# A change to a kernel

A Trainium2 kernel in raw Bass. Each change is traced through the code before it is run; then its result is given, and at the end why.

## The inputs

From the reference program:

~~~python
kernel_name = 'mk_adaln_ffn_d1_seqx_r4_737d5c'
~~~

The reference program's inputs, by name, type and shape:

~~~text
x: float32 [8, 256, 512]
cond_2048: float32 [8, 512]
L0_cond_W_emb: float32 [512, 1024]
L0_cond_b_emb: float32 [1024]
L0_cond_g_norm: float32 [512]
L0_cond_W_qkv: float32 [512, 1536]
L0_cond_g_q: float32 [32]
L0_cond_g_k: float32 [32]
L0_cond_W_out: float32 [512, 512]
L0_ffn_down_w: float32 [512, 256]
L0_ffn_down_b: float32 [256]
L0_ffn_up_w: float32 [256, 512]
L0_ffn_up_b: float32 [512]
L0_ffn_router_w: float32 [512, 8]
L0_ffn_router_b: float32 [8]
L0_ffn_shared_w1: float32 [256, 256]
L0_ffn_shared_b1: float32 [256]
L0_ffn_shared_w2: float32 [256, 256]
L0_ffn_shared_b2: float32 [256]
L0_ffn_core_w: float32 [512, 512]
L0_ffn_core_b: float32 [512]
L0_ffn_e0_w1: float32 [256, 256]
L0_ffn_e0_b1: float32 [256]
L0_ffn_e0_w2: float32 [256, 256]
L0_ffn_e0_b2: float32 [256]
L0_ffn_e1_w1: float32 [256, 512]
L0_ffn_e1_b1: float32 [512]
L0_ffn_e1_w2: float32 [512, 256]
L0_ffn_e1_b2: float32 [256]
L0_ffn_e2_w1: float32 [256, 768]
L0_ffn_e2_b1: float32 [768]
L0_ffn_e2_w2: float32 [768, 256]
L0_ffn_e2_b2: float32 [256]
L0_ffn_e3_w1: float32 [256, 1024]
L0_ffn_e3_b1: float32 [1024]
L0_ffn_e3_w2: float32 [1024, 256]
L0_ffn_e3_b2: float32 [256]
L0_ffn_e4_w1: float32 [256, 256]
L0_ffn_e4_b1: float32 [256]
L0_ffn_e4_w2: float32 [256, 256]
L0_ffn_e4_b2: float32 [256]
L0_ffn_e5_w1: float32 [256, 512]
L0_ffn_e5_b1: float32 [512]
L0_ffn_e5_w2: float32 [512, 256]
L0_ffn_e5_b2: float32 [256]
L0_ffn_e6_w1: float32 [256, 768]
L0_ffn_e6_b1: float32 [768]
L0_ffn_e6_w2: float32 [768, 256]
L0_ffn_e6_b2: float32 [256]
L0_ffn_e7_w1: float32 [256, 1024]
L0_ffn_e7_b1: float32 [1024]
L0_ffn_e7_w2: float32 [1024, 256]
L0_ffn_e7_b2: float32 [256]
~~~

## The kernel

This version passes the check below. Parts that the changes do not touch are left out, as marked.

~~~python
from contextlib import ExitStack
import concourse.bass as bass
from concourse import mybir
ALU = mybir.AluOpType
ACT = mybir.ActivationFunctionType
AX = mybir.AxisListType
F32 = mybir.dt.float32
F32R = mybir.dt.float32r
BF16 = mybir.dt.bfloat16
I32 = mybir.dt.int32
U32 = mybir.dt.uint32
P = 128
HID = [256, 512, 768, 1024, 256, 512, 768, 1024]
HEADS = 16
# ... lines 15 to 17 left out
class Sem:
    def __init__(self, sem):
        self.sem, self.count = sem, 0
    def inc(self, ins, by=1):
        ins.then_inc(self.sem, by)
        self.count += by
        return self.count
def adaln_moe_program(nc, a, out):
    x, cond = a["x"], a["cond"]
    NB, SEQ, D = x.shape
    L = a["down_w"].shape[1]
    E = len(HID)
    NT = NB * SEQ // P
    TB = SEQ // P
    KC = D // P
    LC = L // P
    DH = D // HEADS
    HG = 4
    LAG = 6
    NG = HEADS // HG
# ... lines 38 to 40 left out
    B0 = [sum(NBK[:e]) for e in range(E + 1)]
    NEB = B0[E]
    MAXB = max(NBK)
    ST = 2 * P
    REGION = NB * SEQ + ST
    MAXT = 2 * NB * SEQ // ST + E
    RING = 9
# ... lines 48 to 54 stand in the diff
    slots_dram = nc.dram_tensor("slots_scratch", [E * REGION, L], F32).ap()
    y_dram = nc.dram_tensor("y_scratch", [(MAXT + 1) * ST, L], F32).ap()
    ght_dram = nc.dram_tensor("ght_scratch", [P, NB, LC * SEQ], F32).ap()
    with ExitStack() as top:
        def sbt(name, shape, dt=F32, ctx=top):
            return ctx.enter_context(nc.sbuf_tensor(name, shape, dt))
        def sem(name):
            return top.enter_context(nc.semaphore(name))
        bank = {n: top.enter_context(nc.psum_tensor("ps_" + n, [P, 512], F32))
                for n in ("mm", "t0", "t1", "s0", "s1", "a0", "a1", "pv")}
        b_t, b_s, b_a = (bank["t0"], bank["t1"]), (bank["s0"], bank["s1"]), (bank["a0"], bank["a1"])
        b_mm, b_pv = bank["mm"], bank["pv"]
        resid = sbt("resid", [P, NT, D])
        ident = sbt("ident", [P, P])
        logits = sbt("logits", [P, NT, E])
        onehot = sbt("onehot", [P, 2, NT, E])
        slotf = sbt("slotf", [P, 2, NT])
# ... lines 72 to 74 left out
        slot_idx = sbt("slot_idx", [P, 2, NT], U32)
        gh_tok = sbt("gh_tok", [P, TB, L])
        before = sbt("before", [P, P], BF16)
# ... lines 78 to 91 left out
        def place(dve, b, ranks_at):
            def step(ins):
                dve.wait_ge(v_step.sem, v_step.inc(ins))
            dve.wait_ge(e_rank, b + 1)
            step(dve.tensor_tensor(rank[:], ranks_at[:, 0:TB * E].rearrange("p (t e) -> p t e", e=E),
                                   region0[:].unsqueeze(1).to_broadcast([P, TB, E]), ALU.add))
            tiles = slice(b * TB, (b + 1) * TB)
            for k in range(2):
                v_step.inc(dve.tensor_tensor(picked_slot[:, k, :, :], onehot[:, k, tiles, :], rank[:], ALU.mult))
# ... lines 101 to 112 left out
        with ExitStack() as ph:
            def sb(name, shape, dt=F32):
                return sbt(name, shape, dt, ph)
# ... lines 116 to 122 left out
            xs = sb("xs", [P, KC * SEQ])
            xt = pair("xt", [P, KC, SEQ])
            qkraw = sb("qkraw", [P, 4, D])
            sq = sb("sq", [P, 2, D])
            q_tok = sb("q_tok", [P, TB, HEADS, QW], F32R)
            k_tok = sb("k_tok", [P, TB, HEADS, QW], F32R)
            stacks = sb("stacks", [P, 8, 512], F32R)
            att = sb("att", [P, 4, 512])
            v_tok = sb("v_tok", [P, TB, HEADS, VW])
            o_tok = xs[:].rearrange("p (t d) -> p t d", d=D)
            top8 = sb("top8", [P, TB, 8])
# ... lines 134 to 142 stand in the diff
            rs_b = sb("rs_b", [P, 4 * HEADS])
            ssx = sb("ssx", [P, NT])
            rx = sb("rx", [P, NT])
            cond_row = sb("cond_row", [NB, D])
            condT = sb("condT", [P, KC, NB])
            bemb_col = sb("bemb_col", [P, 2 * KC])
            gnorm_col = sb("gnorm_col", [P, KC])
            aff_scale = sb("aff_scale", [P, KC, NB])
            aff_shift = sb("aff_shift", [P, KC, NB])
            gqk = sb("gqk", [P, DH])
            gk_b = sb("gk_b", [P, DH])
            down_bias = sb("down_bias", [P, L])
            router_bias = sb("router_bias", [P, E])
            oT = stacks[:, 0:2, :], stacks[:, 2:4, :]
            yT = stacks[:, 4:6, :], stacks[:, 6:8, :]
            gyT = oT
            o_f, y_f = att[:, 0:2, :], att[:, 2:4, :]
            gy_f = o_f
# ... lines 161 to 172 stand in the diff
            d_ght = sem("d_ght")
            p_const = sem("p_const")
            pc = Sem(p_const)
            v_wsplit, a_wsplit = Sem(sem("v_wsplit")), Sem(sem("a_wsplit"))
            a_ssx = sem("a_ssx")
            e_condT, e_ada = sem("e_condT"), sem("e_ada")
            v_condT, v_ada = sem("v_condT"), sem("v_ada")
            v_xs, e_xT, a_xaff, v_xT = sem("v_xs"), sem("e_xT"), sem("a_xaff"), sem("v_xT")
            e_qkv, a_mm = sem("e_qkv"), sem("a_mm")
# ... lines 182 to 188 stand in the diff
                sem("e_yT"), sem("v_y"), sem("a_yhi"), sem("v_ylo"), sem("a_gy"), sem("a_gyhi"), sem("v_gylo"))
            e_down, v_h, a_gh, e_router, v_logits = sem("e_down"), sem("v_h"), sem("a_gh"), sem("e_router"), sem("v_logits")
            d_yzero = sem("d_yzero")
            e_core, v_core, e_ghT, a_ghT = sem("e_core"), sem("v_core"), sem("e_ghT"), sem("a_ghT")
            parts = []
            wq_dram = a["w_qkv"].rearrange("(c p) n -> p c n", p=P)
            for c in range(KC):
                parts.append((wq_dram[:, c, :], [w[:, c, :] for w in w_qkv], 3 * D))
            for w, name in ((w_out, "w_out"), (w_core, "core_w"), (w_down, "down_w")):
                n = a[name].shape[1]
                dram = a[name].rearrange("(c p) n -> p c n", p=P)
                parts.append((dram, [t[:].rearrange("p c n -> p (c n)") for t in w], KC * n))
            NPART = len(parts)
            def stage_of(n):
                return stage[n % 2 if n < KC else 0]
# ... lines 204 to 210 stand in the diff
                sp.dma_start(resid[:, 0:TB, :], xt_dram[:, 0:TB, :]).then_inc(d_x[0], 16)
                with nc.allow_non_contiguous_dma(reason="columns of biases and gains"):
                    sp.dma_start(bemb_col[:], a["b_emb"].rearrange("(c p) -> p c", p=P)).then_inc(d_small, 16)
                    sp.dma_start(gnorm_col[:], a["g_norm"].rearrange("(c p) -> p c", p=P)).then_inc(d_small, 16)
                    sp.dma_start(w_router[:], a["router_w"].rearrange("(c p) n -> p c n", p=P)).then_inc(d_small, 16)
                    sp.dma_start(gqk[:], a["g_q"].partition_broadcast(P)).then_inc(d_small, 16)
                    sp.dma_start(gk_b[:], a["g_k"].partition_broadcast(P)).then_inc(d_small, 16)
# ... lines 218 to 250 left out
                sp.wait_ge(p_const, P_ZEROS)
                sp.dma_start(y_dram.rearrange("(n p) d -> p n d", p=P),
                             gh_tok[:, 0, :].unsqueeze(1).to_broadcast([P, (MAXT + 1) * ST // P, L])).then_inc(d_yzero, 16)
                for b in range(NB):
                    sp.wait_ge(a_ghT, b + 1)
                    sp.dma_start(ght_dram[:, b, :], ght).then_inc(d_ght, 16)
                sp.wait_ge(d_ght, 16 * NB)
                sp.wait_ge(d_yzero, 16)
            @block.gpsimd
            def _(pool):
                pc.inc(pool.memset(ident[:], 0.0))
# ... lines 262 to 271 stand in the diff
                                 allow_small_or_imprecise_dtypes=True))
                pc.inc(pool.memset(chosen_sum[:, 0, :], 0.0))
                assert pc.count == P_CONSTS
                pool.wait_ge(e_ada, KC)
                pc.inc(pool.memset(v_tok[:, :, :, DH:VW], 1.0))
                g_b = gqk[:].unsqueeze(1).to_broadcast([P, HEADS, DH])
                for b in range(NB):
                    for n in range(4):
                        pool.wait_ge(a_mm, 6 * b + n + 1)
                        if 4 * b + n >= 2:
                            pool.wait_ge(v_ss, 4 * b + n - 1)
                        if n == 1 and b >= 2:
                            pool.wait_ge(d_ght, 16 * (b - 1))
                        pool.tensor_tensor(sq[:, n % 2, :], qkraw[:, n, :], qkraw[:, n, :], ALU.mult).then_inc(p_sq, 1)
                        if n % 2 == 0:
                            if n == 0 and b == 0:
                                pool.wait_ge(v_ada, 2)
                            pool.wait_ge(p_sq, 4 * b + n + 1)
                            q = qkraw[:, n, :].rearrange("p (h d) -> p h d", d=DH)
                            pool.tensor_tensor(q, q, g_b, ALU.mult).then_inc(p_gq, 1)
                        if n == 1 and b >= 2:
                            scatter(pool, b - 2)
                scatter(pool, NB - 2)
            @block.scalar
            def _(act):
                def row_squares(b):
                    act.wait_ge(d_x[b], 16)
                    for t in range(TB):
                        i = b * TB + t
                        if i >= 8:
                            act.wait_ge(a_ssx, i - 7)
                        act.activation(stacks[:, i % 8, :], resid[:, i, :], ACT.Square,
                                       accum_out=ssx[:, i:i + 1]).then_inc(a_ssx, 1)
                def split_hi(n):
                    act.wait_ge(d_w[n % 2], 16 * (n // 2 + 1))
                    _, (hi, _), size = parts[n]
                    a_wsplit.inc(act.activation(hi, stage_of(n)[:, 0:size], ACT.Copy))
                def x_affine(b):
                    for c in range(KC):
                        src = (b_t[1], b_a[1])[c // 2][:, (c % 2) * SEQ:(c % 2 + 1) * SEQ]
                        if c % 2 == 0:
                            act.wait_ge(e_xT, 2 * b + c // 2 + 1)
                        if c == 0:
# ... lines 315 to 320 stand in the diff
                        act.activation(qkraw[:, n, :], b_mm[:], ACT.Copy).then_inc(a_mm, 1)
                    else:
                        act.activation(v_tok[:, n - 4, :, 0:DH], b_mm[:].rearrange("p (h d) -> p h d", d=DH),
                                       ACT.Copy).then_inc(a_mm, 1)
# ... lines 325 to 334 stand in the diff
                row_squares(0)
                for n in range(W_QKV_PARTS):
                    split_hi(n)
                row_squares(1)
                act.wait_ge(v_ada, 1)
                x_affine(0)
                act.wait_ge(v_wsplit.sem, W_QKV_PARTS)
# ... lines 342 to 349 left out
                act.wait_ge(p_const, P_VONES)
                copy_chunk(0, 4)
                copy_chunk(0, 5)
                q_hi(0, range(4))
                row_squares(4)
                row_squares(5)
                split_hi(W_CORE_PARTS)
# ... lines 357 to 362 stand in the diff
                        if s < HEADS and s % 2 == 0:
                            ev_T(b, s)
                        if s < HEADS and s % HG == HG - 1 and b + 1 < NB:
                            copy_chunk(b + 1, s // HG)
                        if s >= LAG:
                            exp(b, s - LAG)
                    for i in range(2):
                        act.wait_ge(e_oT, 2 * b + i + 1)
                        act.activation(o_f[:, i, :], b_t[i][:], ACT.Copy).then_inc(a_of, 1)
# ... lines 372 to 374 left out
                    for i in range(2):
                        act.wait_ge(v_y, 2 * b + i + 1)
                        act.activation(yT[0][:, i, :], y_f[:, i, :], ACT.Copy).then_inc(a_yhi, 1)
                    for i in range(2):
                        act.activation(gy_f[:, i, :], y_f[:, i, :], ACT.Gelu).then_inc(a_gy, 1)
                    for i in range(2):
                        act.wait_ge(a_gy, 2 * b + i + 1)
                        act.activation(gyT[0][:, i, :], gy_f[:, i, :], ACT.Copy).then_inc(a_gyhi, 1)
                    if b + 1 < NB:
                        q_hi(b + 1, (2, 3))
                        copy_chunk(b + 1, 5)
                    for t in range(TB):
                        act.wait_ge(v_h, 2 * b + t + 1)
# ... lines 388 to 393 stand in the diff
                    act.activation(ght, b_t[0][:], ACT.Copy).then_inc(a_ghT, 1)
            @block.vector
            def _(dve):
                def step(ins):
                    dve.wait_ge(v_step.sem, v_step.inc(ins))
                def rsqrt(dst, tmp, src, mean_over):
                    step(dve.tensor_scalar(src, src, 1.0 / mean_over, EPS, ALU.mult, ALU.add))
                    step(dve.tensor_single_scalar(tmp.bitcast(I32), src.bitcast(I32), 1, ALU.logical_shift_right))
                    step(dve.tensor_scalar(dst.bitcast(I32), tmp.bitcast(I32), -1, 0x5F3759DF, ALU.mult, ALU.add))
                    for _ in range(3):
                        step(dve.tensor_tensor(tmp, dst, dst, ALU.mult))
                        step(dve.scalar_tensor_tensor(out=tmp, in0=tmp, scalar=-0.5, in1=src, op0=ALU.mult, op1=ALU.mult))
                        step(dve.scalar_tensor_tensor(out=dst, in0=tmp, scalar=1.5, in1=dst, op0=ALU.add, op1=ALU.mult))
                def split_lo(n):
                    dve.wait_ge(a_wsplit.sem, n + 1)
                    _, (hi, lo), size = parts[n]
                    v_wsplit.inc(dve.tensor_tensor(lo, stage_of(n)[:, 0:size], hi.bitcast(F32), ALU.subtract))
                def scale_x(b):
                    for t in range(TB):
                        i = b * TB + t
                        dve.tensor_scalar(xs[:, t * D:(t + 1) * D], resid[:, i, :], rx[:, i:i + 1], None,
                                          ALU.mult).then_inc(v_xs, 1)
                def split_x(b):
# ... lines 417 to 420 left out
                    dve.tensor_tensor(lo, xs[:], hi.bitcast(F32), ALU.subtract).then_inc(v_xT, 1)
                def sum_squares(b, n):
                    dve.wait_ge(p_sq, 4 * b + n + 1)
                    dve.tensor_reduce(ss[:, n, :], sq[:, n % 2, :].rearrange("p (h d) -> p h d", d=DH),
                                      AX.X, ALU.add).then_inc(v_ss, 1)
                def head_norms(b):
                    dve.wait_ge(v_ss, 4 * (b + 1))
                    flat = lambda t: t[:].rearrange("p n h -> p (n h)")
                    rsqrt(flat(rs), rs_b[:], flat(ss), DH)
                    dve.wait_ge(p_gq, 2 * (b + 1))
                def normalise(b, ns):
                    for n in ns:
                        q = qkraw[:, n, :].rearrange("p (h d) -> p h d", d=DH)
                        dve.tensor_tensor(q, q, rs[:, n, :].unsqueeze(2).to_broadcast([P, HEADS, DH]),
                                          ALU.mult).then_inc(v_qn, 1)
# ... lines 436 to 442 stand in the diff
                    for t in range(TB):
                        ins = dve.max(top8[:, t, :], logits[:, b * TB + t, :])
                        v_step.inc(ins)
                    dve.wait_ge(v_step.sem, v_step.count)
                    for t in range(TB):
                        v_step.inc(dve.max_index(idx8[:, t, :], top8[:, t, :], logits[:, b * TB + t, :]))
# ... lines 449 to 452 left out
                    for k in range(2):
                        v_step.inc(dve.tensor_tensor(onehot[:, k, tiles, :], iota_e[:, 0:E].unsqueeze(1).to_broadcast([P, TB, E]),
                                                     idxf[:, :, k:k + 1].to_broadcast([P, TB, E]), ALU.is_equal))
                    dve.wait_ge(v_step.sem, v_step.count)
                    step(dve.tensor_tensor(chosen[:], onehot[:, 0, tiles, :], onehot[:, 1, tiles, :], ALU.add))
                    for t in range(TB):
                        ins = dve.tensor_tensor(chosen_sum[:, t + 1, :], chosen_sum[:, t, :], chosen[:, t, :], ALU.add)
# ... lines 460 to 462 left out
                def norm(b, g):
                    dve.wait_ge(e_PV, NG * b + g + 1)
                    pv = b_pv[:, 0:TB * HG * VW].rearrange("p (t j w) -> p t j w", t=TB, w=VW)
                    dve.reciprocal(rden[:], pv[:, :, :, DH]).then_inc(v_rden, 1)
                    dve.wait_ge(v_rden, NG * b + g + 1)
                    for t in range(TB):
                        o = o_tok[:, t, g * HG * DH:(g + 1) * HG * DH].rearrange("p (j d) -> p j d", d=DH)
                        dve.tensor_tensor(o, pv[:, t, :, 0:DH], rden[:, t, :].unsqueeze(2).to_broadcast([P, HG, DH]),
                                          ALU.mult).then_inc(v_norm, 1)
                def row_max(b, h):
                    dve.wait_ge(e_S, HEADS * b + h + 1)
                    dve.tensor_reduce(rowmax[:, (h // HG) % 2, :, h % HG], b_s[h % 2][:].rearrange("p (t k) -> p t k", t=TB),
                                      AX.X, ALU.max).then_inc(v_max, 1)
                dve.wait_ge(e_condT, 1)
                dve.tensor_copy(condT[:], b_s[0][:, 0:KC * NB].rearrange("p (c b) -> p c b", b=NB)).then_inc(v_condT, 1)
                dve.wait_ge(a_ssx, TB)
# ... lines 479 to 488 left out
                step(dve.tensor_tensor(aff_shift[:], ada[:, KC:, :], bemb_col[:, KC:].unsqueeze(2).to_broadcast([P, KC, NB]), ALU.add))
                step(dve.tensor_tensor(aff_scale[:], ada[:, 0:KC, :], bemb_col[:, 0:KC].unsqueeze(2).to_broadcast([P, KC, NB]), ALU.add))
                gn = gnorm_col[:].unsqueeze(2).to_broadcast([P, KC, NB])
                dve.scalar_tensor_tensor(out=aff_scale[:], in0=aff_scale[:], scalar=1.0, in1=gn,
                                         op0=ALU.add, op1=ALU.mult).then_inc(v_ada, 1)
                dve.scalar_tensor_tensor(out=gqk[:], in0=gqk[:], scalar=float(DH) ** -0.5, in1=gk_b[:],
                                         op0=ALU.mult, op1=ALU.mult).then_inc(v_ada, 1)
                for e, hid in enumerate(HID):
                    step(dve.tensor_scalar(router_bias[:, e:e + 1], router_bias[:, e:e + 1],
# ... lines 498 to 504 stand in the diff
                dve.wait_ge(a_ssx, 2 * TB)
                rsqrt(rx[:, TB:2 * TB], rs_b[:, 0:TB], ssx[:, TB:2 * TB], D)
                scale_x(1)
                sum_squares(0, 0)
                split_lo(W_QKV_PARTS)
                sum_squares(0, 1)
# ... lines 511 to 514 left out
                normalise(0, range(4))
                q_lo(0, range(4))
                split_lo(W_CORE_PARTS)
                split_x(1)
                dve.wait_ge(a_ssx, NT)
                rsqrt(rx[:, 2 * TB:NT], rs_b[:, 0:NT - 2 * TB], ssx[:, 2 * TB:NT], D)
                for b in range(NB):
# ... lines 522 to 528 stand in the diff
                            choose(b - 1)
                        if b >= 1 and s == HG:
                            place(dve, b - 1, b_pv)
# ... lines 532 to 539 stand in the diff
                            norm(b, (s - LAG) // HG - 1)
                    for i in range(2):
                        dve.wait_ge(a_of, 2 * b + i + 1)
                        dve.tensor_copy(oT[0][:, i, :], o_f[:, i, :]).then_inc(v_oT, 1)
                        dve.wait_ge(v_oT, 4 * b + 2 * i + 1)
                        dve.tensor_tensor(oT[1][:, i, :], o_f[:, i, :], oT[0][:, i, :].bitcast(F32), ALU.subtract).then_inc(v_oT, 1)
                    if b + 2 < NB:
# ... lines 547 to 553 left out
                    for i in range(2):
                        dve.wait_ge(a_yhi, 2 * b + i + 1)
                        dve.tensor_tensor(yT[1][:, i, :], y_f[:, i, :], yT[0][:, i, :].bitcast(F32), ALU.subtract).then_inc(v_ylo, 1)
                    if b + 1 < NB:
                        q_lo(b + 1, (0, 1))
                    for i in range(2):
                        dve.wait_ge(a_gyhi, 2 * b + i + 1)
                        dve.tensor_tensor(gyT[1][:, i, :], gy_f[:, i, :], gyT[0][:, i, :].bitcast(F32), ALU.subtract).then_inc(v_gylo, 1)
                    for t in range(TB):
# ... lines 563 to 567 left out
                        dve.tensor_tensor(gh_tok[:, t, :], b_a[0][:, t * L:(t + 1) * L], down_bias[:], ALU.add).then_inc(v_h, 1)
# ... lines 569 to 571 left out
                    dve.tensor_tensor(logits[:, b * TB:(b + 1) * TB, :], b_pv[:, 0:TB * E].rearrange("p (t e) -> p t e", e=E),
                                      router_bias[:].unsqueeze(1).to_broadcast([P, TB, E]), ALU.add).then_inc(v_logits, 1)
                    if b + 2 < NB:
                        split_x(b + 2)
                    for t in range(TB):
                        dve.wait_ge(e_core, TB * b + t + 1)
# ... lines 578 to 580 left out
            def _(pe):
# ... lines 582 to 585 left out
                def x_T(b):
# ... lines 587 to 589 left out
                    for half in range(2):
                        if half == 1 and b >= 2:
                            pe.wait_ge(a_exp, HEADS * (b - 1))
                        for c in (2 * half, 2 * half + 1):
                            for t in range(TB):
                                mm = pe.transpose((b_t[1], b_a[1])[half][:, (c % 2) * SEQ + t * P:(c % 2) * SEQ + (t + 1) * P],
                                                  xs[:, t * D + c * P:t * D + (c + 1) * P], ident[:])
                        mm.then_inc(e_xT, 1)
                CHUNKS = [(0, 0), (0, 1), (1, 0), (1, 1), (0, 2), (1, 2)]
                def qkv(b, n, c):
                    t, part = CHUNKS[n]
# ... lines 601 to 607 left out
                    mm = three(b_mm[:], [w[:, c, t * P:(t + 1) * P] for w in xt],
                               [w[:, c, part * D:(part + 1) * D] for w in w_qkv], c == 0, c == KC - 1)
                    if c == KC - 1:
                        mm.then_inc(e_qkv, 1)
                def stack_T(b, h):
                    if h == 0:
                        pe.wait_ge(v_qlo, 4 * (b + 1))
                        if b >= 1:
                            pe.wait_ge(a_ghT, b)
                    if h == 1:
                        pe.wait_ge(a_xaff, KC * min(b + 2, NB))
                    if h >= 2:
                        if h % 2 == 0:
                            pe.wait_ge(a_evT, 8 * b + h // 2)
# ... lines 622 to 633 stand in the diff
                        pe.wait_ge(a_evT, 8 * b + h // 2 + 1)
                    else:
                        pe.wait_ge(v_evT, 8 * b + h // 2 + 1)
                    if h >= 2:
# ... lines 638 to 644 stand in the diff
                    mm.then_inc(e_S, 1)
                def max_T(b, g):
                    pe.wait_ge(v_max, HEADS * b + HG * (g + 1))
                    pe.wait_ge(v_evT, 8 * b + min(2 * g + 3, HEADS // 2))
                    for t in range(TB):
                        mm = pe.transpose(b_t[1][0:HG, t * P:(t + 1) * P], rowmax[:, g % 2, t, :], ident[:])
# ... lines 651 to 669 stand in the diff
                    pe.wait_ge(a_exp, HEADS * b + h + 1)
                    if j == 0:
                        if g >= 1:
                            pe.wait_ge(v_norm, 2 * (NG * b + g))
                        else:
                            pe.wait_ge(a_mm, 6 * b + 6)
                            if b >= 1:
                                pe.wait_ge(v_slot, b)
                    for t in range(TB):
                        for k in range(TB):
                            o = (t * HG + j) * VW
                            mm = pe.matmul(b_pv[:, o:o + VW], att[:, h % 4, k * SEQ + t * P:k * SEQ + (t + 1) * P],
                                           v_tok[:, k, h, :], start=k == 0, stop=k == TB - 1)
                    if j == HG - 1:
                        mm.then_inc(e_PV, 1)
# ... lines 685 to 691 stand in the diff
                                mm = pe.transpose(b_t[half][:, (c % 2) * SEQ + t * P:(c % 2) * SEQ + (t + 1) * P],
                                                  o_tok[:, t, c * P:(c + 1) * P], ident[:])
                        mm.then_inc(e_oT, 1)
                def feat(w, c):
                    return w[:, c // 2, (c % 2) * SEQ:(c % 2 + 1) * SEQ]
                def y_T(b):
                    pe.wait_ge(v_oT, 4 * (b + 1))
                    if b == 0:
                        pe.wait_ge(v_wsplit.sem, W_OUT_PARTS)
                    for f in range(KC):
                        for c in range(KC):
                            mm = three(b_s[f // 2][:, (f % 2) * SEQ:(f % 2 + 1) * SEQ],
# ... lines 704 to 707 left out
                def down_and_router(b):
# ... lines 709 to 712 left out
                    pe.wait_ge(a_exp, HEADS * (b + 1))
                    for t in range(TB):
                        for c in range(KC):
                            mm = three(b_a[0][:, t * L:(t + 1) * L], [feat(w, c)[:, t * P:(t + 1) * P] for w in yT],
# ... lines 717 to 723 left out
                def core(b):
                    pe.wait_ge(a_gyhi, 2 * (b + 1))
                    pe.wait_ge(v_gylo, 2 * (b + 1))
                    for t in range(TB):
# ... lines 728 to 730 left out
                        mm.then_inc(e_core, 1)
                def gh_T(b):
                    pe.wait_ge(a_gh, TB * (b + 1))
                    for c in range(LC):
                        for t in range(TB):
                            mm = pe.transpose(b_t[0][:, c * SEQ + t * P:c * SEQ + (t + 1) * P], gh_tok[:, t, c * P:(c + 1) * P], ident[:])
                    mm.then_inc(e_ghT, 1)
                pe.wait_ge(d_small, 16 * SMALL)
                pe.wait_ge(p_const, P_IDENT)
                for c in range(KC):
                    mm = pe.transpose(b_s[0][:, c * NB:(c + 1) * NB], cond_row[:, c * P:(c + 1) * P], ident[0:NB, 0:NB])
# ... lines 742 to 754 left out
                for b in range(NB):
                    for s in range(HEADS + LAG + 1):
                        if s < HEADS:
                            stack_T(b, s)
                            if b + 1 < NB:
                                qkv(b + 1, s // HG, s % HG)
                        if LAG <= s < HEADS + LAG:
                            scores_T(b, s - LAG)
                        if 1 <= s <= HEADS:
# ... lines 764 to 768 left out
                        if s > HG and s % HG == 1 and s // HG <= NG:
                            max_T(b, s // HG - 1)
# ... lines 771 to 783 left out
        with ExitStack() as ph:
            def sb(name, shape, dt=F32):
                return sbt(name, shape, dt, ph)
# ... lines 787 to 791 left out
            acc = sb("acc", [P, NT, L])
# ... lines 793 to 795 left out
            ghT_f = sb("ghT_f", [P, 2, QB * LC * SEQ])
            ghT = pair("ghT", [P, 2, QB * LC * SEQ])
# ... lines 798 to 812 left out
            y_rows = sb("y_rows", [P, 2, NT])
            y_idx = sb("y_idx", [P, 2, NT], U32)
            picked = sb("picked2", [P, 2, NT, E])
            ex = sb("ex", [P, NT, E])
            gate = sb("gate", [P, 2, NT])
            zz = sb("zz", [P, 4, NT])
            gx = sb("gx", [P, NT, KX])
# ... lines 820 to 824 left out
            gxT = wst[0][0:KX].rearrange("p k w n -> p (k w n)")[:, 0:NT * P]
            upst = wst[0][:, NBK[0]].rearrange("p w n -> p (w n)")
            assert LC * D == 2 * LC * BLK and NT * P <= NBK[2] * 2 * LC * BLK
# ... lines 828 to 878 left out
            def _(sp):
# ... lines 880 to 898 left out
                sp.dma_start(corr_rhs[2 * E:KX, :], a["s_b2"].unsqueeze(0)).then_inc(d_misc, 16)
# ... lines 900 to 903 left out
                sp.wait_ge(d_slots, 16 * 2 * NT)
# ... lines 905 to 922 left out
                for i in range(NT):
                    sp.wait_ge(v_up, i + 1)
                    sp.dma_start(out_dram[:, i, :], resid[:, i, :]).then_inc(d_out, 16)
                sp.wait_ge(d_out, 16 * NT)
            @block.gpsimd
            def _(pool):
                pk.inc(pool.memset(y_slots[:], 0.0))
                pk.inc(pool.memset(gx[:, :, E:2 * E], 1.0))
                pk.inc(pool.memset(gx[:, :, 2 * E:KX], SHARED_SCALE))
                def split_lo(n, src, slot):
                    for w, hi_ready in ((0, a_whi), (1, v_whi)):
                        pool.wait_ge(hi_ready, n + 1)
                        pool.tensor_tensor(ring[1][:, slot, w, :], src[:, w, :], ring[0][:, slot, w, :].bitcast(F32),
                                           ALU.subtract).then_inc(p_wlo, 1)
# ... lines 937 to 947 left out
                for e in range(2, E):
# ... lines 949 to 952 left out
                    if e == 4:
                        pool.wait_ge(d_misc, 16 * MISC)
                        pk.inc(pool.tensor_tensor(bias_out[:, 0, :], bias_out[:, 0, :], bias_out[:, 1, :], ALU.add))
                    if e >= 4:
                        pool.wait_ge(pk.sem, P_CONST + 1)
                        for i in range((e - 4) * NT // 4, (e - 3) * NT // 4):
                            pk.inc(pool.tensor_tensor(resid[:, i, :], resid[:, i, :], bias_out[:, 0, :], ALU.add))
                pool.wait_ge(v_idx, 1)
                pool.wait_ge(a_stored, 1)
                for i in range(NT):
# ... lines 963 to 970 left out
            def _(act):
                def split_w1(n, src, slot):
                    act.activation(ring[0][:, slot, 0, :], src[:, 0, :], ACT.Copy).then_inc(a_whi, 1)
# ... lines 974 to 983 left out
                for u in range(NB + 1):
# ... lines 985 to 994 left out
                    if u == 2:
                        act.wait_ge(d_misc, 16 * MISC)
                        act.activation(w_up[0][:], upst, ACT.Copy).then_inc(a_uhi, 1)
                    if u >= 1:
                        for tt in range(2):
                            act.wait_ge(e_y, (u - 1) * 2 + tt + 1)
                            act.activation(acc[:, (u - 1) * 2 + tt, :], y_bank[(u - 1) % 2][tt][:, 0:L], ACT.Copy,
# ... lines 1002 to 1005 left out
                act.activation(xT[0][:], x_bank[:], ACT.Copy).then_inc(a_xhi, 1)
                for e in range(E):
# ... lines 1008 to 1011 left out
                    with act.Fori(first[e], first[e + 1]) as T:
# ... lines 1013 to 1018 left out
                        act.activation(xT[0][:], x_bank[:], ACT.Copy).then_inc(a_xhi, 1)
                        act.wait_ge(d_y, T * 16 + 16)
                        for tt in range(2):
                            act.wait_ge(e_y, T * 2 + (Y0 + tt + 1))
                            act.activation(y_slots[:, tt, :], y_bank[0][tt][:, 0:L], ACT.Copy).then_inc(a_y, 1)
# ... lines 1024 to 1030 left out
                act.activation(stored[:], ident[0:1, 0:1], ACT.Copy).then_inc(a_stored, 1)
                image_rows(act, 1, image_row, first[E])
                for i in range(NT):
# ... lines 1034 to 1036 left out
                    act.activation(accT[0][:, i % 2, :], bank[("t0", "t1")[i % 2]][:, 0:LC * P], ACT.Copy).then_inc(a_ahi, 1)
            @block.vector
            def _(dve):
                def step(ins):
                    dve.wait_ge(vk.sem, vk.inc(ins))
                def split_gh(q):
# ... lines 1043 to 1047 left out
                    dve.tensor_tensor(ghT[1][:, q % 2, :], ghT_f[:, q % 2, :], ghT[0][:, q % 2, :].bitcast(F32),
                                      ALU.subtract).then_inc(v_glo, 1)
# ... lines 1050 to 1053 left out
                def split_hid(k, hb, done, by):
# ... lines 1055 to 1057 left out
                    dve.tensor_tensor(hid[1][:, k % 2, hb, :], hid_f[:, k % 2, hb, :], hid[0][:, k % 2, hb, :].bitcast(F32),
                                      ALU.subtract).then_inc(v_hlo, by)
# ... lines 1060 to 1062 left out
                for w, hi_ready in ((0, a_whi), (1, v_whi)):
                    dve.wait_ge(hi_ready, 1)
                    dve.tensor_tensor(ring[1][:, SHARED_SLOT, w, :], wst[1][:, MAXB - 1, w, :],
                                      ring[0][:, SHARED_SLOT, w, :].bitcast(F32), ALU.subtract).then_inc(v_slo, 1)
                split_gh(0)
                split_gh(1)
                def tiles():
# ... lines 1070 to 1075 left out
                    step(dve.tensor_scalar(first_f[:, 0:1], counts[:, 0:1], 0.0, None, ALU.mult))
# ... lines 1077 to 1081 left out
                    step(dve.tensor_scalar(row_f[:, 2, :], first_f[:, 0:E], 1.0, float(ST), ALU.add, ALU.mult))
                    step(dve.tensor_tensor(row_f[:, 1, :], row_f[:, 2, :], counts[:], ALU.add))
                    dve.tensor_copy(route_i[:, 1:3, 0:E], row_f[:, 0:2, :]).then_inc(v_rows, 1)
                def logits_down():
                    step(dve.tensor_reduce(zz[:, 0, :], logits[:], AX.X, ALU.max))
                    dve.tensor_tensor(ex[:], logits[:], zz[:, 0, :].unsqueeze(2).to_broadcast([P, NT, E]),
                                      ALU.subtract).then_inc(v_gate, 1)
                def route():
                    step(dve.tensor_tensor(row_f[:, 2, :], row_f[:, 2, :], region0[:], ALU.subtract))
                    for k in range(2):
                        step(dve.tensor_tensor(picked[:, k], onehot[:, k], row_f[:, 2, :].unsqueeze(1).to_broadcast([P, NT, E]), ALU.mult))
# ... lines 1093 to 1095 left out
                def probabilities():
# ... lines 1097 to 1100 left out
                    step(dve.tensor_tensor(picked[:, 1], onehot[:, 1], ex[:], ALU.mult))
                    step(dve.tensor_reduce(zz[:, 2, :], picked[:, 1], AX.X, ALU.add))
                    step(dve.tensor_tensor(zz[:, 2, :], zz[:, 2, :], zz[:, 1, :], ALU.mult))
                    dve.tensor_tensor(zz[:, 2, :], zz[:, 2, :], zz[:, 1, :], ALU.subtract).then_inc(v_gate, 1)
                def gates():
# ... lines 1106 to 1108 left out
                    step(dve.tensor_tensor(gate[:, 1, :], gate[:, 0, :], zz[:, 2, :], ALU.mult))
                    for k in range(2):
                        step(dve.tensor_tensor(picked[:, k], onehot[:, k], gate[:, k, :].unsqueeze(2).to_broadcast([P, NT, E]), ALU.mult))
                    step(dve.tensor_tensor(picked[:, 0], picked[:, 0], picked[:, 1], ALU.add))
                    dve.wait_ge(pk.sem, P_CONST)
                    dve.tensor_scalar(gx[:, :, 0:E], picked[:, 0], -1.0, 1.0, ALU.mult, ALU.add).then_inc(v_gates, 1)
                first = []
                for u in range(NB):
# ... lines 1117 to 1131 left out
                    if u == 2:
                        dve.wait_ge(a_uhi, 1)
                        dve.tensor_tensor(w_up[1][:], upst, w_up[0][:].bitcast(F32), ALU.subtract).then_inc(v_ulo, 1)
                dve.wait_ge(a_xhi, 1)
                dve.tensor_tensor(xT[1][:], x_bank[:], xT[0][:].bitcast(F32), ALU.subtract).then_inc(v_xlo, 1)
                for e in range(E):
# ... lines 1138 to 1141 left out
                    with dve.Fori(first[e], first[e + 1]) as T:
# ... lines 1143 to 1146 left out
                        dve.tensor_tensor(xT[1][:], x_bank[:], xT[0][:].bitcast(F32), ALU.subtract).then_inc(v_xlo, 1)
# ... lines 1148 to 1150 left out
                for q in range(NT // 4):
                    dve.wait_ge(e_gxT, q + 1)
                    dve.tensor_copy(gxT[:, q * 4 * P:(q + 1) * 4 * P], h_bank[q // 2][q % 2][0:KX, :]).then_inc(v_gxT, 1)
                for i in range(NT + 2):
                    if i < NT:
                        dve.wait_ge(d_got[i % YR], 32 * (i // YR + 1))
                        for k in range(2):
                            step(dve.scalar_tensor_tensor(out=acc[:, i, :], in0=y_got[:, i % YR, k, :], scalar=gate[:, k, i:i + 1],
                                                          in1=acc[:, i, :], op0=ALU.mult, op1=ALU.add))
                        dve.wait_ge(e_corr, i + 1)
                        dve.tensor_tensor(acc[:, i, :], acc[:, i, :], h_bank[0][i % 2][:, 0:L], ALU.add).then_inc(v_sum, 1)
                    if 1 <= i <= NT:
                        w = i - 1
                        dve.wait_ge(a_ahi, w + 1)
                        dve.tensor_tensor(accT[1][:, w % 2, :], bank[("t0", "t1")[w % 2]][:, 0:LC * P], accT[0][:, w % 2, :].bitcast(F32),
                                          ALU.subtract).then_inc(v_alo, 1)
                    if i >= 2:
                        w = i - 2
                        dve.wait_ge(e_up, w + 1)
                        if w == 0:
                            dve.wait_ge(pk.sem, P_RESID + NT)
                        dve.tensor_tensor(resid[:, w, :], resid[:, w, :], y_bank[0][w % 2][:], ALU.add).then_inc(v_up, 1)
            @block.tensor
            def _(pe):
# ... lines 1175 to 1191 left out
                def shared_hidden(u):
# ... lines 1193 to 1198 left out
                    for hb in range(HB):
                        hidden(h_bank[u % 2][hb], SHARED_SLOT, hb,
                               lambda c: [w[:, q % 2, (u % QB) * LC * SEQ + c * SEQ:(u % QB) * LC * SEQ + (c + 1) * SEQ]
                                          for w in ghT]).then_inc(e_h, 1)
                def x_T(ready):
                    pe.wait_ge(d_xs, ready)
                    for c in range(LC):
                        for t in range(2):
                            mm = pe.transpose(x_bank[:, c * ST + t * P:c * ST + (t + 1) * P], x_slots[:, t, c * P:(c + 1) * P], ident[:])
# ... lines 1208 to 1248 left out
                for q in range(NT // 4):
                    for t in range(4):
                        mm = pe.transpose(h_bank[q // 2][q % 2][0:KX, t * P:(t + 1) * P], gx[:, 4 * q + t, :], ident[:])
# ... lines 1252 to 1256 left out
                pe.wait_ge(v_gxT, NT // 4)
                for part in d_m:
                    pe.wait_ge(part, 8 * E)
                corr(0)
                corr(1)
                for i in range(NT + 1):
                    if i < NT:
# ... lines 1264 to 1266 left out
                        for c in range(LC):
                            mm = pe.transpose(bank[("t0", "t1")[i % 2]][:, c * P:(c + 1) * P], acc[:, i, c * P:(c + 1) * P], ident[:])
                        mm.then_inc(e_aT, 1)
                        if i + 2 < NT:
# ... lines 1271 to 1312 left out
~~~

## The check

Each version is built for the chip and then run in the instruction-level simulator with its race detector on. The run must end, and the outputs must be finite and agree with the reference within bounds. A version can fail by a data race, a semaphore race, a deadlock, NaN or inf, wrong values, a read of memory that it has not written, or a refusal by the build. The simulator fills memory that was never written with NaN and refuses most reads of bytes that still belong to an earlier tile. The race detector takes semaphore waits and drains, with what follows from them, as order. Queue order serves between TensorE's matmuls and transposes, except in the row-tile case below; on another engine it does not order a compute instruction's write after an earlier compute instruction's read, whatever the distance. It also counts as data races, when nothing orders them, two engines on one PSUM bank and 32-partition quadrant, reads included; two matmuls from different row tiles of one tiling mode into one bank and quadrant; and two Pool instructions in which different Q7 cores both read or both write the same 16 partitions, the cores being counted from each operand's start partition. A wait on an engine's compute instruction covers its earlier compute instructions. Most reads of SBUF or PSUM bytes last written under another tensor's name are refused, padding included.

## Change 1, to the kernel above

~~~diff
--- before.py
+++ after.py
@@ -48,7 +48,7 @@
     CH = 512
     NCH = NB * SEQ // CH
     VW = DH + 1
-    QW = 4 * DH
+    QW = 3 * DH
     assert SEQ == 256 and D == 512 and L == 256 and DH == 32 and TB == 2
     xt_dram = x.rearrange("b (t p) d -> p (b t) d", p=P)
     out_dram = out.rearrange("b (t p) d -> p (b t) d", p=P)
@@ -134,9 +134,7 @@
             idx8 = sb("idx8", [P, TB, 8], U32)
             idxf = sb("idxf", [P, TB, 8])
             ght = sq[:, 1, :]
-            negmax_row = sb("negmax_row", [P, 2, SEQ], F32R)
             rowmax = sb("rowmax", [P, 2, TB, HG])
-            sel = sb("sel", [P, HG, P], F32R)
             rden = sb("rden", [P, TB, HG])
             ss = sb("ss", [P, 4, HEADS])
             rs = sb("rs", [P, 4, HEADS])
@@ -161,12 +159,12 @@
             stage = att[:].rearrange("p a b -> p (a b)"), qkraw[:].rearrange("p a b -> p (a b)")
             emb_stage = sq[:].rearrange("p a b -> p (a b)"), v_tok[:].rearrange("p t h w -> p (t h w)")[:, 0:2 * D]
             def quarter(n, part):
-                w = (q_tok, k_tok)[n % 2][:, n // 2, :, :]
+                w = (q_tok, k_tok)[n % 2][:, n // 2, :, :].rearrange("p h (r d) -> p h r d", d=DH)
                 if n % 2 == 0:
-                    return w.rearrange("p h (r l d) -> p h r l d", l=2, d=DH)[:, :, :, part, :]
-                return w.rearrange("p h (l r d) -> p h l r d", l=2, d=DH)[:, :, part, :, :]
-            def twice(n):
-                return qkraw[:, n, :].rearrange("p (h d) -> p h d", d=DH).unsqueeze(2).to_broadcast([P, HEADS, 2, DH])
+                    return w[:, :, 1:2, :] if part else w[:, :, 0:3:2, :]
+                return w[:, :, 2:3, :] if part else w[:, :, 0:2, :]
+            def times(n, r):
+                return qkraw[:, n, :].rearrange("p (h d) -> p h d", d=DH).unsqueeze(2).to_broadcast([P, HEADS, r, DH])
             d_x = [sem(f"d_x{b}") for b in range(NB)]
             d_small, d_wemb = sem("d_small"), [sem("d_wemb0"), sem("d_wemb1")]
             d_w = [sem("d_w0"), sem("d_w1")]
@@ -182,7 +180,7 @@
             p_sq, p_gq, v_ss = sem("p_sq"), sem("p_gq"), sem("v_ss")
             v_qn, a_qhi, v_qlo = sem("v_qn"), sem("a_qhi"), sem("v_qlo")
             e_T, a_evT, v_evT = sem("e_T"), sem("a_evT"), sem("v_evT")
-            e_S, v_max, e_mT, v_mrow = sem("e_S"), sem("v_max"), sem("e_mT"), sem("v_mrow")
+            e_S, v_max, e_mT, v_mrow, a_sel = sem("e_S"), sem("v_max"), sem("e_mT"), sem("v_mrow"), sem("a_sel")
             e_ST, a_exp, e_PV, v_rden, v_norm = sem("e_ST"), sem("a_exp"), sem("e_PV"), sem("v_rden"), sem("v_norm")
             e_oT, a_of, v_oT = sem("e_oT"), sem("a_of"), sem("v_oT")
             e_yT, v_y, a_yhi, v_ylo, a_gy, a_gyhi, v_gylo = (
@@ -204,7 +202,7 @@
             W_QKV_PARTS, W_OUT_PARTS, W_CORE_PARTS, W_DOWN_PARTS = KC, KC + 1, KC + 2, KC + 3
             block = ph.enter_context(nc.Block())
             SMALL = 8
-            P_IDENT, P_ZEROS, P_CONSTS, P_VONES = 2, 4, 8, 9
+            P_IDENT, P_ZEROS, P_CONSTS, P_VONES = 2, 3, 7, 8
             @block.sync
             def _(sp):
                 sp.dma_start(cond_row[:], cond).then_inc(d_small, 16)
@@ -262,10 +260,9 @@
                 pool.wait_ge(p_const, 1)
                 pc.inc(pool.affine_select(out=ident[:], in_=ident[:], compare_op=ALU.not_equal, fill=1.0,
                                           base=0, pattern=[[-1, P]], channel_multiplier=1))
-                pc.inc(pool.memset(negmax_row[:].bitcast(F32), 0.0))
                 pc.inc(pool.memset(gh_tok[:], 0.0))
                 pc.inc(pool.memset(ones[:], 1.0))
-                pool.wait_ge(p_const, 5)
+                pool.wait_ge(p_const, 4)
                 pc.inc(pool.affine_select(out=before[:], in_=ones[:], compare_op=ALU.is_gt, fill=0.0,
                                           base=0, pattern=[[1, P]], channel_multiplier=-1))
                 pc.inc(pool.iota(iota_e[:], pattern=[[1, E + 1]], base=0, channel_multiplier=0,
@@ -315,6 +312,14 @@
                             act.wait_ge(e_xT, 2 * b + 2)
                         act.activation(xs[:, c * SEQ:(c + 1) * SEQ], src, ACT.Identity,
                                        bias=aff_shift[:, c, b:b + 1], scale=aff_scale[:, c, b:b + 1]).then_inc(a_xaff, 1)
+                def select_heads(b):
+                    if b == 0:
+                        act.wait_ge(a_ssx, NT)
+                    else:
+                        act.wait_ge(e_core, TB * b)
+                    act.activation(stacks[QW:QW + HG, :, SEQ:2 * SEQ].rearrange("p (r j) n -> p r j n", j=HG),
+                                   ident[QW:QW + HG, QW:QW + HG].unsqueeze(1).unsqueeze(3).to_broadcast([HG, 2, HG, SEQ]),
+                                   ACT.Copy).then_inc(a_sel, 1)
                 def copy_chunk(b, n):
                     act.wait_ge(e_qkv, 6 * b + n + 1)
                     if n < 4:
@@ -325,10 +330,10 @@
                 def q_hi(b, ns):
                     for n in ns:
                         act.wait_ge(v_qn, 4 * b + n + 1)
-                        act.activation(quarter(n, 0), twice(n), ACT.Copy).then_inc(a_qhi, 1)
+                        act.activation(quarter(n, 0), times(n, 2), ACT.Copy).then_inc(a_qhi, 1)
                 def ev_T(b, h):
                     act.wait_ge(e_T, HEADS * b + h + 1)
-                    act.activation(stacks[:, h % 8, :], b_t[h % 2][:], ACT.Copy).then_inc(a_evT, 1)
+                    act.activation(stacks[0:QW, h % 8, :], b_t[h % 2][0:QW, :], ACT.Copy).then_inc(a_evT, 1)
                 def exp(b, h):
                     act.wait_ge(e_ST, HEADS * b + h + 1)
                     act.activation(att[:, h % 4, :], b_a[h % 2][:], ACT.Exp).then_inc(a_exp, 1)
@@ -357,6 +362,7 @@
                 row_squares(6)
                 row_squares(7)
                 x_affine(1)
+                select_heads(0)
                 act.wait_ge(v_wsplit.sem, NPART)
                 for b in range(NB):
                     for s in range(HEADS + LAG):
@@ -388,6 +394,8 @@
                         act.activation(gh_tok[:, t, :], gh_tok[:, t, :], ACT.Gelu).then_inc(a_gh, 1)
                     if b + 2 < NB:
                         x_affine(b + 2)
+                    if b + 1 < NB:
+                        select_heads(b + 1)
                     act.wait_ge(e_ghT, b + 1)
                     if b >= 1:
                         act.wait_ge(d_ght, 16 * b)
@@ -436,7 +444,7 @@
                 def q_lo(b, ns):
                     for n in ns:
                         dve.wait_ge(a_qhi, 4 * b + n + 1)
-                        dve.tensor_tensor(quarter(n, 1), twice(n), quarter(n, 0).bitcast(F32), ALU.subtract).then_inc(v_qlo, 1)
+                        dve.tensor_tensor(quarter(n, 1), times(n, 1), quarter(n, 0)[:, :, 0:1, :].bitcast(F32), ALU.subtract).then_inc(v_qlo, 1)
                 def choose(b):
                     tiles = slice(b * TB, (b + 1) * TB)
                     dve.wait_ge(v_logits, b + 1)
@@ -498,7 +506,6 @@
                                            -COST_LAMBDA * 2 * L * hid, None, ALU.add))
                 dve.wait_ge(p_const, P_CONSTS)
                 step(dve.tensor_scalar(region0[:], iota_e[:, 0:E], float(REGION), None, ALU.mult))
-                step(dve.tensor_copy(sel[:], ident[:, 0:HG].unsqueeze(2).to_broadcast([P, HG, P])))
                 split_lo(2)
                 split_lo(3)
                 split_x(0)
@@ -522,7 +529,7 @@
                     for s in range(HEADS + LAG + 1):
                         if s < HEADS and s % 2 == 1:
                             dve.wait_ge(e_T, HEADS * b + s + 1)
-                            dve.tensor_copy(stacks[:, s % 8, :], b_t[1][:]).then_inc(v_evT, 1)
+                            dve.tensor_copy(stacks[0:QW, s % 8, :], b_t[1][0:QW, :]).then_inc(v_evT, 1)
                         if 1 <= s <= HEADS:
                             row_max(b, s - 1)
                         if b >= 1 and s == 1:
@@ -532,8 +539,10 @@
                         if s > HG and s % HG == 1 and s // HG <= NG:
                             g = s // HG - 1
                             dve.wait_ge(e_mT, NG * b + g + 1)
-                            dve.tensor_scalar(negmax_row[0:HG, g % 2, :], b_t[1][0:HG, 0:SEQ], -1.0, None,
-                                              ALU.mult).then_inc(v_mrow, 1)
+                            for i in range(g % 2 * HG, (g % 2 + 1) * HG, 2):
+                                dve.tensor_scalar(stacks[QW:QW + HG, i:i + 2, 0:SEQ],
+                                                  b_t[1][0:HG, 0:SEQ].unsqueeze(1).to_broadcast([HG, 2, SEQ]),
+                                                  -1.0, None, ALU.mult).then_inc(v_mrow, 1)
                         if s >= HG and s % HG == 0 and s <= HEADS and b + 1 < NB:
                             sum_squares(b + 1, s // HG - 1)
                         if s >= LAG + HG and (s - LAG) % HG == 0:
@@ -622,12 +631,12 @@
                         else:
                             pe.wait_ge(v_evT, 8 * b + h // 2)
                     if h >= 7 and h % HG == HG - 1:
-                        pe.wait_ge(v_mrow, NG * b + h // HG)
+                        pe.wait_ge(v_mrow, 2 * (NG * b + h // HG))
                     for half, src in ((0, q_tok), (1, k_tok)):
                         for t in range(TB):
                             w = src[:, t, h, :].bitcast(F32)
                             o = (half * TB + t) * P
-                            mm = pe.transpose(b_t[h % 2][:, o:o + P], w, ident[:])
+                            mm = pe.transpose(b_t[h % 2][0:QW, o:o + P], w, ident[:])
                     mm.then_inc(e_T, 1)
                 def scores(b, h):
                     if h % 2 == 0:
@@ -638,7 +647,7 @@
                         pe.wait_ge(v_max, HEADS * b + h - 1)
                     elif b >= 1:
                         pe.wait_ge(v_core, TB * b)
-                    st = stacks[:, h % 8, :]
+                    st = stacks[0:QW, h % 8, :]
                     for t in range(TB):
                         mm = pe.matmul(b_s[h % 2][:, t * SEQ:(t + 1) * SEQ], st[:, t * P:(t + 1) * P], st[:, SEQ:2 * SEQ],
                                        start=True, stop=True)
@@ -651,19 +660,20 @@
                     mm.then_inc(e_mT, 1)
                 def scores_T(b, h):
                     g, j = h // HG, h % HG
-                    if j == 0:
-                        pe.wait_ge(v_mrow, NG * b + g + 1)
+                    if h == 0:
+                        pe.wait_ge(a_sel, b + 1)
+                    if j % 2 == 0:
+                        pe.wait_ge(v_mrow, 2 * (NG * b + g) + j // 2 + 1)
                     if h >= 2:
                         pe.wait_ge(a_exp, HEADS * b + h - 1)
                     else:
                         if b >= 1:
                             pe.wait_ge(v_h, TB * b)
                         pe.wait_ge(a_xaff, KC * min(b + 2, NB))
-                    st = stacks[:, h % 8, :]
+                    st = stacks[0:QW + HG, h % 8, :]
                     for k in range(TB):
-                        o = b_a[h % 2][:, k * SEQ:(k + 1) * SEQ]
-                        pe.matmul(o, st[:, SEQ + k * P:SEQ + (k + 1) * P], st[:, 0:SEQ], start=True, stop=False)
-                        mm = pe.matmul(o, sel[:, j, :], negmax_row[:, g % 2, :], start=False, stop=True)
+                        mm = pe.matmul(b_a[h % 2][:, k * SEQ:(k + 1) * SEQ], st[:, SEQ + k * P:SEQ + (k + 1) * P], st[:, 0:SEQ],
+                                       start=True, stop=True)
                     mm.then_inc(e_ST, 1)
                 def values(b, h):
                     g, j = h // HG, h % HG
@@ -685,7 +695,7 @@
                 def o_T(b):
                     pe.wait_ge(v_norm, 2 * NG * (b + 1))
                     pe.wait_ge(a_evT, 8 * (b + 1))
-                    pe.wait_ge(v_mrow, NG * (b + 1))
+                    pe.wait_ge(v_mrow, 2 * NG * (b + 1))
                     for half in range(2):
                         for c in (2 * half, 2 * half + 1):
                             for t in range(TB):
~~~

### Trace

1. The diff, hunk by hunk.
 - QW goes from 128 to 96, so q_tok and k_tok shrink.
 - negmax_row and sel are removed.
 - `quarter` is rewritten over 3 pieces, and `twice` becomes `times(n, r)`.
 - A semaphore a_sel is added.
 - P_ZEROS, P_CONSTS and P_VONES become 3, 7 and 8. The negmax memset goes and the Pool wait becomes 4.
 - `select_heads` is new on ScalarE. It writes stacks rows 96:100, columns 256:512, all 8 slots.
 - q_hi and q_lo use the new shapes. ev_T and the DVE evacuation cover rows 0:96.
 - `select_heads(0)` and `select_heads(b + 1)` are called.
 - The sel copy is removed from DVE.
 - DVE writes the negated maxima into stacks rows 96:100, columns 0:256, with two instructions per group.
 - PE: v_mrow waits are doubled, transposes go to rows 0:96, scores contracts 96 rows, and scores_T contracts 100 rows in one matmul.

2. Constants. Pool increments: ident memset 1, affine_select 2, gh_tok 3, ones 4, before 5, iota 6, chosen_sum 7. The assert wants P_CONSTS = 7. The v_tok ones make 8 = P_VONES. SP reads gh_tok after P_ZEROS = 3, its own memset. The wait for 4 covers `ones`. All agree.

3. Algebra of the pieces. q (n even): part 0 takes `0:3:2`, pieces 0 and 2, and part 1 takes piece 1, giving [hi, lo, hi]. k: part 0 takes 0:2, part 1 takes 2:3, giving [hi, hi, lo]. The dot product is qhi·khi + qlo·khi + qhi·klo; only lo·lo is dropped, a product of two rounding remainders. Shapes: hi output [128,16,2,32] against times(n,2), lo [128,16,1,32] against times(n,1) and `quarter(n, 0)[:, :, 0:1, :]`. All 96 columns are written before the transposes, which wait for v_qlo.

4. The added rows. Slot h%8 with j = h%4 has K columns where row 96+m holds ident[96+m, 96+j], 1 only for m = j. The output view (r j) with j=4 makes slot r*4+j, and the input broadcasts [4,4] to [4,2,4,256], index j on the third dim. The Q columns of row 96+m hold −max of head m of the group, since max_T puts head m on partition m. The sum over four rows gives −max of head j for each query column. This is what the sel matmul added.

5. Legality. DVE reads b_t[1] at partitions 0:4 and writes stacks at 96:100. It has one PSUM input and no second SBUF tensor, so the quadrant hang rule does not arise. ScalarE reads ident at 96 and writes at 96, four partitions inside the last quadrant. Outputs have dtype F32R, as the matmul needs. scores with 96 rows and scores_T with 100 both start at row 0 and span more than 64 rows, so they occupy the full-height tile. Each matmul output is 256 columns in one bank. The former zero padding to 128 rows is no longer needed because no short contraction remains.

6. Does ScalarE read ident before it is made? `act.wait_ge(p_const, P_VONES)` stands before copy_chunk(0, 4), ahead of select_heads(0). The Pool chain covers both ident instructions.

7. Who else writes stacks rows 96:100 at the start? row_squares writes whole slots on ScalarE; select_heads(0) waits a_ssx for NT = 8 and follows them. DVE writes negmax after e_mT, which follows v_max, e_S and a_evT on ScalarE, later than those squares. Closed for b = 0.

8. Could select_heads(b+1) overwrite oT, yT or gyT still in use? They fill all rows of slots 0 to 7. It waits e_core for 2(b+1), the end of core(b). core waits a_gyhi and v_gylo for 2(b+1), so DVE's subtractions, including the earlier yT ones, are done. Core's own reads are done by the increment. down_and_router reads yT; ScalarE has also waited v_h. The PE order of router and core is in left-out lines; DVE takes h, logits, then core, and core's inputs become ready later, which fits router first.

9. Does that new wait close a cycle? ScalarE now holds ght(b) until core(b) ends. scores(b+1, 0) waits v_core for 2(b+1), so core(b) must already precede it on PE. stack_T(b+1, 0) waits a_ghT, which now needs core(b). Core's printed waits are a_gyhi and v_gylo, both produced before this point; gh_T needs a_gh, also earlier. x_affine(b+2) stands before select_heads as well. No printed edge goes from core back to a_ghT or a_sel. DVE waits e_core at its own batch tail, which places core(b) there.

10. v_mrow counts. Group g in batch b gives 2(4b+g)+1 after slots i, i+1 and +2 after the other two. scores_T h=0, b=0 waits 1, j=2 waits 2; h=12, b=3 waits 2·15+1 = 31; j=2 waits 32. Slots for g=1 are 4,5 then 6,7, equal to h%8. stack_T h=7 waits 2·(4b+1), both reads of group 0; h=15 waits 2·(4b+3). o_T waits 2·4·(b+1), both reads of group 3. So no PE write to b_t[1] meets a DVE read.

11. Is the negmax write ahead of old readers? Group g reuses the slots of g−2. Its last scores_T, h = 4g−5, is issued at s = 4g+1; max_T(g) is issued at s = 4g+5. DVE waits e_mT for it, and PE completion covers earlier matmuls. At g = 0 and 1 of a later batch the earlier readers are y, down and core matmuls, also earlier on PE.

12. Do ev_T and the new writes overlap? ev_T covers rows 0:96, select columns 256:512 and negmax columns 0:256 of rows 96:100. The three are disjoint. scores reads rows 0:96 only, so negmax may land during it.

13. End of batch: DVE writes oT over rows that select_heads wrote; a_of orders ScalarE, and e_oT orders all scores_T reads. ScalarE writes yT over DVE negmax rows: o_T waited v_mrow, and yT follows v_y. Then select_heads(b+1) restores the ones that these copies destroyed, in every slot, and a_sel = b+2 guards scores_T(b+1, 0). Batch 3 needs a_sel 4, and calls total 1+3 = 4.

14. Removed sel copy: it stood between v_step steps that count dynamically, and its P_CONSTS wait stays in place. No printed line still names sel, negmax_row or twice.

15. Weighing. The riskiest new access is select_heads(b+1) over rows used by yT and gyT; `act.wait_ge(e_core, TB * b)` closes it, with the router's position on PE as the unprinted part. Every other count and range closes. The forecast is a pass.

Verdict before the run: it passes the check (chance of passing: 88 in 100).

### Result

The version passed the check.

## Why change 1 passed

A near version failed with a data race:

~~~text
RaceCondition: Serialization hazard (Pool instruction with Q7 core 0 reading SBUF partitions 96-111 then Pool instruction with Q7 core 6 reading SBUF partitions 96-111): the earlier instruction is Pool instruction #20 and engine Pool is only synchronized with Pool instructions through #19 when the current instruction issues; two Q7 cores both reading, or both writing, the same 16 SBUF partitions at the same time can corrupt data and hang the Pool engine (seen on trn2 hardware). Make the Pool engine wait for the earlier instruction's completion before it issues the current one.
Earlier instruction:
[cut]
~~~

From that version to this one (the hunks that bear on the fault; 2 others are left out):

~~~diff
--- before.py
+++ after.py
@@ -272,16 +272,6 @@
                 pool.wait_ge(e_ada, KC)
                 pc.inc(pool.memset(v_tok[:, :, :, DH:VW], 1.0))
-                def select_heads(b):
-                    if b == 0:
-                        pool.wait_ge(a_ssx, NT)
-                    else:
-                        pool.wait_ge(e_core, TB * b)
-                    one = ident[QW:QW + HG, QW:QW + HG].unsqueeze(1).unsqueeze(3).to_broadcast([HG, 2, HG, SEQ])
-                    pool.tensor_copy(stacks[QW:QW + HG, :, SEQ:2 * SEQ].rearrange("p (r j) n -> p r j n", j=HG),
-                                     one).then_inc(p_sel, 1)
                 g_b = gqk[:].unsqueeze(1).to_broadcast([P, HEADS, DH])
                 for b in range(NB):
-                    if b >= 1:
-                        select_heads(b - 1)
                     for n in range(4):
                         pool.wait_ge(a_mm, 6 * b + n + 1)
@@ -299,5 +289,4 @@
                         if n == 1 and b >= 2:
                             scatter(pool, b - 2)
-                select_heads(NB - 1)
                 scatter(pool, NB - 2)
             @block.scalar
@@ -324,4 +313,12 @@
                         act.activation(xs[:, c * SEQ:(c + 1) * SEQ], src, ACT.Identity,
                                        bias=aff_shift[:, c, b:b + 1], scale=aff_scale[:, c, b:b + 1]).then_inc(a_xaff, 1)
+                def select_heads(b):
+                    if b == 0:
+                        act.wait_ge(a_ssx, NT)
+                    else:
+                        act.wait_ge(e_core, TB * b)
+                    act.activation(stacks[QW:QW + HG, :, SEQ:2 * SEQ].rearrange("p (r j) n -> p r j n", j=HG),
+                                   ident[QW:QW + HG, QW:QW + HG].unsqueeze(1).unsqueeze(3).to_broadcast([HG, 2, HG, SEQ]),
+                                   ACT.Copy).then_inc(a_sel, 1)
                 def copy_chunk(b, n):
                     act.wait_ge(e_qkv, 6 * b + n + 1)
@@ -366,4 +363,5 @@
                 row_squares(7)
                 x_affine(1)
+                select_heads(0)
                 act.wait_ge(v_wsplit.sem, NPART)
                 for b in range(NB):
@@ -397,4 +395,6 @@
                     if b + 2 < NB:
                         x_affine(b + 2)
+                    if b + 1 < NB:
+                        select_heads(b + 1)
                     act.wait_ge(e_ghT, b + 1)
                     if b >= 1:
~~~

The change's easiest point to break is `select_heads`: it touches only partitions 96 to 99 (`QW:QW + HG`), between neighbours that start at partition 0. Here it is an `act.activation`, guarded by `act.wait_ge(a_ssx, NT)` or `act.wait_ge(e_core, TB * b)`, and no Pool instruction touches those rows at an offset start.

The near version issued the same copy as `pool.tensor_copy(...)` in the Pool loop. The rule, from the message and the check's statement, counts Q7 cores from each operand's start partition. With a start of 96, core 0 reads the block 96-111. A full-height operand starting at 0 gives that block to core 6. The message names exactly these two reads, with Pool synchronized only through #19.

The pair is likely the `ident` read of `select_heads(b - 1)`, then the `qkraw` reads of `pool.tensor_tensor(sq[:, n % 2, :], ...)`. Between them stands `pool.wait_ge(a_mm, 6 * b + n + 1)`, which waits for ScalarE. For b = 1, n = 0 its chunk is finished on TensorE at s = 3, before `scores_T(0, 0)` at s = 6, the first user of `p_sel`, so nothing there proves the copy done. Moving the copy to ScalarE removes the offset-start Pool operand. The hazard is real on trn2; the chip itself was not run.

The trace in hindsight. The forecast was right. Steps 6 to 8 decided it: ident, `row_squares` and yT/gyT are ordered before `select_heads`. Step 7, "NT = 8", is false: `row_squares(7)` indexes `d_x[7]`, so NB = 8, TB = 2 and NT = 16. Step 13, "Batch 3 needs a_sel 4, and calls total 1+3 = 4", is false as the total: the last batch is 7, needs 8, and calls total 1+7 = 8. Step 5's "no short contraction remains" holds in the sense that the matmul over the padded maxima is gone; contractions are now 96 and 100 rows, and every row read is written. Steps 8 and 9 rested on left-out PE order; the pass shows no race or deadlock there. No step asked why the copy sits on ScalarE rather than Pool.

To carry over. When a small copy on partitions that do not start at 0 is added to a kernel, check its engine: on Pool, recount the Q7 cores from each operand's start partition against the neighbouring Pool instructions before and after it, and look between the two for a Pool wait that covers the earlier one's completion, or an explicit drain.
